# A change to a kernel

A Trainium2 kernel in raw Bass. Each change is traced through the code before it is run; then its result is given, and at the end why.

## The inputs

From the reference program:

~~~python
kernel_name = 'mk_rec_standalone_d1_rec_r8_d6fe87'
~~~

The reference program's inputs, by name, type and shape:

~~~text
r_dense_inputs: float32 [2048, 8]
r_sparse_inputs: int32 [2048, 3]
r_seq_inputs: int32 [2048, 40, 2]
r_item_inputs: int32 [2048, 2]
L0_rec_emb_sparse: float32 [3, 12500, 64]
L0_rec_emb_seq: float32 [2, 12500, 64]
L0_rec_att_W1: float32 [512, 80]
L0_rec_att_b1: float32 [80]
L0_rec_att_W2: float32 [80, 40]
L0_rec_att_b2: float32 [40]
L0_rec_att_Wf: float32 [40, 1]
L0_rec_att_bf: float32 [1]
L0_rec_bn_gamma: float32 [456]
L0_rec_bn_beta: float32 [456]
L0_rec_bn_mean: float32 [456]
L0_rec_bn_var: float32 [456]
L0_rec_ffn_W1: float32 [456, 80]
L0_rec_ffn_b1: float32 [80]
L0_rec_ffn_a1: float32 [80]
L0_rec_ffn_W2: float32 [80, 40]
L0_rec_ffn_b2: float32 [40]
L0_rec_ffn_a2: float32 [40]
L0_rec_out_W: float32 [40, 1]
L0_rec_out_b: float32 [1]
~~~

## The kernel

This version passes the check below. Parts that the changes do not touch are left out, as marked.

~~~python
from contextlib import ExitStack
import concourse.bass as bass
from concourse import mybir
F32 = mybir.dt.float32
I32 = mybir.dt.int32
BF16 = mybir.dt.bfloat16
ALU = mybir.AluOpType
ACT = mybir.ActivationFunctionType
AX = mybir.AxisListType
P = 128
MASKED = -2.0 ** 32 + 1
BN_EPS = 0.001
def build(nc, dense, sparse, seq, item, emb_sparse, emb_seq, att_w1, att_b1, att_w2, att_b2, att_wf, att_bf,
          bn_gamma, bn_beta, bn_mean, bn_var, ffn_w1, ffn_b1, ffn_a1, ffn_w2, ffn_b2, ffn_a2, out_w, out_b, identity, out):
    ROWS, L, NB = seq.shape
    V, E = emb_seq.shape[1:]
    NS, ND = sparse.shape[1], dense.shape[1]
    D = NB * E
    A1, A2 = att_w2.shape
    H1, H2 = ffn_w2.shape
    TILES = ROWS // P
    PAIRS = TILES // 2
    G = 4
    GROUPS = L // G
    N = G * P
    SEQ, NX = L * NB, L * NB + NB
    W = 2 * P
    SHARE = 7
    ROWS_AT = ((0, 1, 2, 3, 4), (5, 6, 7, 8, 9))
    PACE = 5
    USER_AT = 2
    FETCHED = 10
    LANES = P // TILES
    UP = 64
    MP = 3
    LAST = GROUPS - 1
    SD = L - MP
    MC = MP * P
    MK = MP * NB
    VH = V // 2
    CH = -(-VH // P)
    FULL = VH // CH
    SHORT = VH - FULL * CH
    SPLITS = 3
    HOTS = 14
    PER = 5
    AHEAD = 13
    MADE = 16
    RANGES = [(0, 13), (13, 25), (25, 37), (37, 49)]
    PIECES = len(RANGES) * NB
    SLOTS = 3
    assert FULL == P - 1 and 0 < SHORT < CH and (2 * CH) % HOTS == 0 and AHEAD + SHARE * PER + 1 == CH and RANGES[-1][1] == CH and V % 2 == 0 and MP == G - 1
    assert D == P and A2 <= UP and TILES % 2 == 0 and GROUPS % 2 == 0 and GROUPS == 10
    key_rows = nc.dram_tensor("key_rows", (2, (TILES + 1) * MK, P), F32).ap()
    seq_table = emb_seq.rearrange("n v e -> (n v) e")
    sparse_table = emb_sparse.rearrange("n v e -> (n v) e")
    USER, ITEM, DENSE = (0, D), (D, D), (2 * D, ND)
    SPARSE_A, SPARSE_B = (2 * D + ND, 2 * E), (2 * D + ND + 2 * E, (NS - 2) * E)
    CHUNKS = [USER, ITEM, DENSE, SPARSE_A, SPARSE_B]
    ctx = ExitStack()
    with ctx:
        def sb(name, shape, dt=F32):
            return ctx.enter_context(nc.sbuf_tensor(name, shape, dt))
        def ps(name):
            return ctx.enter_context(nc.psum_tensor(name, [P, 512], F32))
        def sem(name):
            return ctx.enter_context(nc.semaphore(name))
        raw = sb("raw", [P, TILES + 1, NX], I32)
        raw_sparse = sb("raw_sparse", [P, TILES, NS], I32)
        idx_sparse = sb("idx_sparse", [P, TILES, NS], I32)
# ... lines 71 to 80 left out
        PIECE = RANGES[0][1] * 2 * E
        staged = [hist[:, 1, k * PIECE:(k + 1) * PIECE].rearrange("p (c e) -> p c e", e=2 * E) for k in range(SLOTS)]
        keys = [sb(f"keys{h}", [P, 2, NB * MC]) for h in range(2)]
        RB, RC = 3, NB * MC // 3
        rel = [sb(f"rel{h}", [P, RB, RC + 8], BF16) for h in range(2)]
        lane = sb("lane", [P, 1], I32)
# ... lines 87 to 92 left out
        sparse_rows = sb("sparse_rows", [P, TILES, NS * E])
        dense_rows = sb("dense_rows", [P, TILES + 1, ND])
        dense_now = sb("dense_now", [P, 2, ND])
        ident = sb("ident", [P, P])
# ... lines 97 to 105 left out
        fw1 = sb("fw1", [P, len(CHUNKS), H1])
        fb1 = sb("fb1", [H1, 1])
        fa1 = sb("fa1", [H1, 1])
        fw2 = sb("fw2", [H1, H2])
        fb2 = sb("fb2", [H2, 1])
        fa2 = sb("fa2", [H2, 1])
        ow = sb("ow", [H2, 1])
        ob = sb("ob", [1, 1])
# ... lines 114 to 123 left out
        KEYS = (TILES + 1) * MK
# ... lines 125 to 138 left out
        part = sb("part", [H1, ROWS])
        x_sparse = pool[:, 0:2 * W].rearrange("p (k w) -> p k w", k=2)
        z1, n1, y1 = (pool[0:H1, (2 + i) * W:(3 + i) * W] for i in range(3))
        z2, n2, y2 = (pool[0:H2, (5 + i) * W:(6 + i) * W] for i in range(3))
        score = pool[0:1, 8 * W:8 * W + ROWS]
        assert 8 * W + ROWS <= spare
        turned = [ps(f"turned{s}") for s in range(2)]
        pre1 = [ps(f"pre1{s}") for s in range(2)]
        mid = ps("mid")
        sums = ps("sums")
        grown = [ps(f"grown{n}") for n in range(NB)]
        pre2, logits = mid[:, 0:N // 2], mid[:, N // 2:N // 2 + L]
# ... lines 151 to 163 left out
        idx_ready = sem("idx_ready")
        idx_step = sem("idx_step")
        items_landed = [sem(f"items_landed{h}") for h in range(2)]
        sparse_fetched = [sem(f"sparse_fetched{p}") for p in range(2)]
        sparse_landed = [sem(f"sparse_landed{p}") for p in range(PAIRS)]
        group_landed = [[sem(f"group{g}_landed{h}") for g in range(GROUPS)] for h in range(2)]
        lane_numbered = sem("lane_numbered")
# ... lines 171 to 206 left out
        rel_ready = sem("rel_ready")
        rel_used = sem("rel_used")
        hot_ready = sem("hot_ready")
        hot_used = sem("hot_used")
        grown_done = sem("grown_done")
        picked_ready = sem("picked_ready")
        rows_turned = sem("rows_turned")
        rows_copied = sem("rows_copied")
        sparse_turned = sem("sparse_turned")
        sparse_copied = sem("sparse_copied")
        part_done = sem("part_done")
        part_ready = sem("part_ready")
        user_turned = sem("user_turned")
        user_copied = sem("user_copied")
        ffn1_done = sem("ffn1_done")
        z1_step = sem("z1_step")
        y1_ready = sem("y1_ready")
        ffn2_done = sem("ffn2_done")
        z2_ready = sem("z2_ready")
        n2_ready = sem("n2_ready")
        y2_ready = sem("y2_ready")
        score_done = sem("score_done")
        score_ready = sem("score_ready")
        def wait(eng, semaphore, count):
            eng.wait_ge(semaphore, count)
            eng.nop(nofuse=True)
        block = ctx.enter_context(nc.Block())
        @block.sync
        def _(sp):
# ... lines 236 to 238 left out
            with nc.allow_non_contiguous_dma(reason="short index rows and vectors by partition"):
# ... lines 240 to 247 left out
                for half in range(2):
                    rows = slice(UP * half, UP * half + A2)
                    sp.dma_start(b2[rows, :], att_b2.rearrange("(p o) -> p o", o=1)).then_inc(att_weights_loaded, 16)
                    sp.dma_start(wf[rows, half:half + 1], att_wf).then_inc(att_weights_loaded, 16)
                sp.dma_start(bf[:, :], att_bf.rearrange("(p o) -> p o", o=1).broadcast_to([P, 1]))\
                    .then_inc(att_weights_loaded, 16)
                sp.dma_start(dense_rows[:, 0:TILES, :], dense.rearrange("(t p) n -> p t n", p=P)).then_inc(ffn_weights_loaded, 16)
                for c, (first, k) in enumerate(CHUNKS):
                    sp.dma_start(fw1[0:k, c, :], ffn_w1[first:first + k, :]).then_inc(ffn_weights_loaded, 16)
                    for v, vector in enumerate((bn_gamma, bn_beta, bn_mean, bn_var)):
                        sp.dma_start(bn[0:k, v, c:c + 1], vector[first:first + k].rearrange("(p o) -> p o", o=1))\
                            .then_inc(ffn_weights_loaded, 16)
                for tile, vector in ((fb1, ffn_b1), (fa1, ffn_a1), (fb2, ffn_b2), (fa2, ffn_a2), (ob, out_b)):
                    sp.dma_start(tile[:, :], vector.rearrange("(p o) -> p o", o=1)).then_inc(ffn_weights_loaded, 16)
                sp.dma_start(fw2[:, :], ffn_w2).then_inc(ffn_weights_loaded, 16)
                sp.dma_start(ow[:, :], out_w).then_inc(ffn_weights_loaded, 16)
                sp.dma_start(raw[:, 1:TILES, SEQ:NX], item_tiles[:, 1:TILES, :]).then_inc(idx_rest_loaded, 16)
                sp.dma_start(raw_sparse[:, :, :], sparse_tiles).then_inc(idx_rest_loaded, 16)
            def load_keys(half, tile):
                for kind in range(2):
                    rows = key_rows[kind, bass.ds(tile * MK, MK), :].rearrange("m b -> (m b)")
                    sp.dma_start(keys[half][:, kind, :], rows.unsqueeze(0).broadcast_to([P, MK * P]))\
                        .then_inc(keys_landed[half], 16)
            taken = [sp.alloc_register(f"row_number{i}") for i in range(FETCHED)]
            halves = sparse_table.rearrange("v (h e) -> v h e", h=2)
            def fetch_rows(first, end):
                for lane in range(first, end):
                    sp.load(taken, idx_sparse[lane:lane + 1, :, :].rearrange("p t n -> p (t n)")[:, 0:FETCHED])
                    for i in range(FETCHED):
                        row = sp.snap(taken[i], min_val=0, max_val=NS * V - 1)
                        tile, n = i // NS, i % NS
                        sp.dma_start(sparse_rows[lane:lane + 1, tile, n * E:(n + 1) * E].rearrange("p (h e) -> p h e", h=2),
                                     halves[bass.ds(row, 1), :, :]).then_inc(sparse_fetched[tile // 2], 16)
            sp.wait_ge(sparse_idx_ready, 1)
            fetch_rows(0, LANES)
            for tile in range(TILES - 1):
                sp.wait_ge(picked_ready, tile + 1)
                if tile + 2 < TILES:
                    load_keys(tile % 2, tile + 2)
                fetch_rows((tile + 1) * LANES, (tile + 2) * LANES)
            sp.wait_ge(score_ready, PAIRS)
            sp.dma_start(out.rearrange("r o -> o r"), score[:, :]).then_inc(stored, 16)
            sp.wait_ge(stored, 16)
        ATT_LOADS = 16 * 8
        FFN_LOADS = 16 * (1 + 5 * len(CHUNKS) + 7)
        @block.gpsimd
        def _(gp):
            def gather(rows, table, index, landed):
                gp.indirect_dma_start(rows, None, table, bass.IndirectOffsetOnAxis(ap=index, axis=0)).then_inc(landed, 16)
            gp.iota(lane[:, :], [[0, 1]], base=0, channel_multiplier=1).then_inc(lane_numbered, 1)
            with gp.Fori(0, PAIRS) as pair:
                for half in range(2):
# ... lines 300 to 322 left out
        def _(pe):
# ... lines 324 to 334 left out
            def turn_user(tile):
                pe.wait_ge(user_ready, tile + 3)
                nc.tensor.transpose(sums[:, 2 * P:3 * P], user[:, :], ident[:, :]).then_inc(user_turned, 1)
            def part_of(tile, half):
                pe.wait_ge(user_copied, tile + 1)
                for c in (1, 2, 0):
                    k = CHUNKS[c][1]
                    last = nc.tensor.matmul(sums[0:H1, 3 * P:4 * P], fw1[0:k, c, :], x[half][0:k, c, :], start=(c == 1),
                                            stop=(c == 0))
                last.then_inc(part_done, 1)
            def grow(tile, half, first, end):
                for c in range(first, end):
                    slot = (half * CH + c) % HOTS
                    for r, (begin, _) in enumerate(RANGES):
                        if c == begin:
                            pe.wait_ge(piece_ready, NB * (r + 1))
                    pe.wait_ge(hot_ready, tile * CH + (c + 1))
                    for n in range(NB):
                        for k in range(SPLITS):
                            last = nc.tensor.matmul(grown[n][:, 0:MC], split[n][:, c, k, :], hot[:, slot, n * MC:(n + 1) * MC],
                                                    start=(c == 0 and k == 0), stop=(c == CH - 1 and k == SPLITS - 1))
                    last.then_inc(hot_used, 1)
            grow(0, 0, 0, AHEAD)
            def body(tile, half, pair, first, last):
                base = tile * GROUPS
                def turn_group(g):
                    pe.wait_ge(group_landed[half][g], 16 * NB * (1 if g == LAST else G) * (pair + 1))
                    for j in range(1 if g == LAST else G):
                        step = g * G + j
                        done = nc.tensor.transpose(turned[g % 2][:, j * P:(j + 1) * P],
                                                   hist[:, half, step * D:(step + 1) * D], ident[:, :])
                    if g == LAST:
                        pe.wait_ge(picked_ready, tile + 1)
                        for n in range(NB):
                            done = nc.tensor.matmul(turned[g % 2][n * E:(n + 1) * E, P:N], fold[:, :], picked[:, n, :],
                                                    start=True, stop=True)
                    done.then_inc(group_turned, 1)
                def turn_rows():
                    for j in range(MP):
                        last = nc.tensor.transpose(turned[0][:, j * P:(j + 1) * P], hist_t[:, LAST % 2, (j + 1) * P:(j + 2) * P],
                                                   ident[:, :])
                    last.then_inc(rows_turned, 1)
                def layer1(g):
                    pe.wait_ge(group_copied, base + (g + 1))
                    nc.tensor.matmul(pre1[g % 2][0:A1, :], w1_hist[:, :], hist_t[:, g % 2, :], start=True, stop=False)
                    pe.wait_ge(product_ready, base + (g + 1))
                    nc.tensor.matmul(pre1[g % 2][0:A1, :], w1_prod, prod_t[:, g % 2, :], start=False, stop=True)\
                        .then_inc(layer1_done, 1)
                def layer2(g):
                    pe.wait_ge(hidden1_ready, base + (g + 1))
                    for k in range(2):
                        last = nc.tensor.matmul(pre2[UP * k:UP * (k + 1), :], w2[:, :],
                                                hidden1[:, g % 2, k * N // 2:(k + 1) * N // 2], start=True, stop=True)
                    last.then_inc(layer2_done, 1)
                def logits_of(g):
                    pe.wait_ge(hidden2_ready, base + (g + 1))
                    for j in range(2):
                        last = nc.tensor.matmul(logits[:, g * G + 2 * j:g * G + 2 * j + 2],
                                                hidden2[:, j * P:(j + 1) * P], wf[:, :], start=True, stop=True)
                    return last
# ... lines 395 to 398 left out
                nc.tensor.transpose(mid[:, 0:P], items[:, half, :], ident[:, :])
                nc.tensor.transpose(mid[0:ND, P:2 * P], dense_now[:, half, :], ident[:, :]).then_inc(item_turned, 1)
                if not first:
                    pe.wait_ge(rows_copied, tile)
                turn_group(0)
                pe.wait_ge(item_copied, tile + 1)
                nc.tensor.matmul(mid[0:A1, 0:P], w1_item[:, :], item_t[:, :], start=True, stop=True).then_inc(item_part_done, 1)
                for g in range(GROUPS):
                    if g < SHARE:
# ... lines 408 to 411 left out
                        ends = [at + 2, at + 4, at + PER]
                    else:
                        at, to, other, ends = 0, tile, half, [0, 0, 0]
                    if g < LAST:
                        turn_group(g + 1)
                    grow(to, other, at, ends[0])
                    layer1(g)
# ... lines 419 to 440 left out
                    body(pair * 2 + half, half, pair, False, False)
            for half in range(2):
                body(TILES - 2 + half, half, PAIRS - 1, False, half == 1)
            def turn_sparse(p):
                fetched = min(max(FETCHED - 2 * NS * p, 0), 2 * NS)
                if fetched > 0:
                    pe.wait_ge(sparse_fetched[p], 16 * P * fetched)
                if fetched < 2 * NS:
                    pe.wait_ge(sparse_landed[p], 16 * (2 * NS - fetched))
                for h in range(2):
                    rows = sparse_rows[:, 2 * p + h, :]
                    nc.tensor.transpose(turned[1][:, h * P:(h + 1) * P], rows[:, 0:2 * E], ident[:, :])
                    last = nc.tensor.transpose(turned[1][0:SPARSE_B[1], W + h * P:W + (h + 1) * P], rows[:, 2 * E:NS * E],
                                               ident[:, :])
                last.then_inc(sparse_turned, 1)
            def ffn1(p):
                pe.wait_ge(sparse_copied, p + 1)
                nc.tensor.matmul(pre1[0][0:H1, 0:W], fw1[:, 3, :], x_sparse[:, 0, :], start=True, stop=False)
                nc.tensor.matmul(pre1[0][0:H1, 0:W], fw1[0:SPARSE_B[1], 4, :], x_sparse[0:SPARSE_B[1], 1, :], start=False,
                                 stop=True).then_inc(ffn1_done, 1)
            def ffn2(p):
                pe.wait_ge(y1_ready, p + 1)
                nc.tensor.matmul(pre2[0:H2, 0:W], fw2[:, :], y1[:, :], start=True, stop=True).then_inc(ffn2_done, 1)
            def output(p):
                pe.wait_ge(y2_ready, p + 1)
                if p > 0:
                    pe.wait_ge(score_ready, p)
                nc.tensor.matmul(pre1[1][0:1, 0:W], ow[:, :], y2[:, :], start=True, stop=True).then_inc(score_done, 1)
            pe.wait_ge(softmax_step, TILES * 2)
            for p in range(PAIRS):
                turn_sparse(p)
                if p > 0:
                    ffn2(p - 1)
                ffn1(p)
                if p > 0:
                    output(p - 1)
                if p == USER_AT:
                    turn_user(TILES - 1)
# ... lines 479 to 483 left out
        def _(act):
            act.sem_inc(rows_copied, 1)
            def relate(half):
                return nc.scalar.activation(rel[half][:, :, 0:RC], keys[half][:, 0, :].rearrange("p (a b) -> p a b", a=RB),
                                            ACT.Identity, bias=lane_key[:, :])
            def load_piece(q):
                n, (first, end), k = q % NB, RANGES[q // NB], q % SLOTS
                body = emb_seq[n, 0:2 * FULL * CH, :].rearrange("(p c) e -> p (c e)", c=2 * CH)
                act.dma_start(staged[k][0:112, 0:end - first, :], body[0:112, first * 2 * E:end * 2 * E]).then_inc(piece_landed[k], 16)
                act.dma_start(staged[k][112:FULL, 0:end - first, :], body[112:FULL, first * 2 * E:end * 2 * E])\
                    .then_inc(piece_landed[k], 16)
                held = min(end, SHORT) - first
                if held > 0:
                    tail = emb_seq[n, 2 * (FULL * CH + first):2 * (FULL * CH + first + held), :].rearrange("c e -> (c e)").unsqueeze(0)
                    act.dma_start(staged[k][FULL:P, 0:held, :], tail).then_inc(piece_landed[k], 16)
            landed = [0] * SLOTS
            def split_high(q):
                n, (first, end), k = q % NB, RANGES[q // NB], q % SLOTS
                landed[k] += 16 * (3 if first < SHORT else 2)
                act.wait_ge(piece_landed[k], landed[k])
                nc.scalar.copy(split[n][:, first:end, 0, :], staged[k][:, 0:end - first, :]).then_inc(high_ready, 1)
            def split_middle(q):
                n, (first, end), k = q % NB, RANGES[q // NB], q % SLOTS
                act.wait_ge(rest_ready, q + 1)
                nc.scalar.copy(split[n][:, first:end, 1, :], staged[k][:, 0:end - first, :]).then_inc(middle_ready, 1)
                if q + SLOTS < PIECES:
                    act.wait_ge(piece_ready, q + 1)
                    load_piece(q + SLOTS)
            def load_keys(half, tile):
                for kind in range(2):
                    rows = key_rows[kind, tile * MK:(tile + 1) * MK, :].rearrange("m b -> (m b)")
                    act.dma_start(keys[half][:, kind, :], rows.unsqueeze(0).broadcast_to([P, MK * P]))\
                        .then_inc(keys_landed[half], 16)
# ... lines 517 to 539 left out
            act.wait_ge(padded, 1)
            nc.scalar.activation(std[:, :], bn[:, 3, :], ACT.Sqrt, bias=eps[:, :]).then_inc(std_ready, 1)
            act.wait_ge(bn_ready, 1)
            def normalised(to, c, region):
                k = CHUNKS[c][1]
                return nc.scalar.activation(to, region, ACT.Identity, scale=bn_scale[0:k, c:c + 1],
                                            bias=bn_shift[0:k, c:c + 1])
            def final_user(tile, half):
                act.wait_ge(user_turned, tile + 1)
                normalised(x[half][:, 0, :], 0, sums[:, 2 * P:3 * P]).then_inc(user_copied, 1)
            def final_part(tile):
                wait(act, part_done, tile + 1)
                nc.scalar.activation(part[:, bass.ds(tile * P, P)], sums[0:H1, 3 * P:4 * P], ACT.Identity, bias=fb1[:, :])\
                    .then_inc(part_ready, 1)
            def weigh(tile):
                act.preload_act_table(ACT.Exp)
                act.wait_ge(max_ready, tile + 1)
                nc.scalar.activation(weight[:, :], logit[:, :], ACT.Exp, bias=neg_max[:, :], accum_out=total[:, :])\
                    .then_inc(weights_ready, 1)
                act.preload_act_table(ACT.Sigmoid)
            def body(tile, half, pair, first, last):
                base = tile * GROUPS
                def copy_group(g, slot):
                    act.wait_ge(group_turned, base + (g + 1))
                    nc.scalar.copy(hist_t[:, slot, :], turned[slot][:, :]).then_inc(group_copied, 1)
                def sigmoid1(g, slot):
                    act.wait_ge(item_added, base + (g + 1))
                    nc.scalar.activation(hidden1[:, slot, :], pre1[slot][0:A1, :], ACT.Sigmoid).then_inc(hidden1_ready, 1)
                def sigmoid2(g):
                    act.wait_ge(layer2_done, base + (g + 1))
                    nc.scalar.activation(hidden2[:, :], pre2[:, :], ACT.Sigmoid, bias=b2[:, :])\
                        .then_inc(hidden2_ready, 1)
                act.wait_ge(item_turned, tile + 1)
                nc.scalar.copy(item_t[:, :], mid[:, 0:P])
                normalised(x[half][:, 1, :], 1, mid[:, 0:P])
                normalised(x[half][0:ND, 2, :], 2, mid[0:ND, P:2 * P]).then_inc(item_copied, 1)
                copy_group(0, 0)
                act.wait_ge(item_part_done, tile + 1)
                nc.scalar.activation(item_part[:, :], mid[0:A1, 0:P], ACT.Identity, bias=b1[:, :]).then_inc(item_part_ready, 1)
                for g in range(GROUPS):
                    if g >= 2:
                        sigmoid2(g - 2)
                    if g < LAST:
                        copy_group(g + 1, (g + 1) % 2)
                    if not first and g == 0:
                        weigh(tile - 1)
                    sigmoid1(g, g % 2)
                    if not first and g == len(ROWS_AT):
                        final_user(tile - 1, 1 - half)
                    if not first and g == len(ROWS_AT) + 1:
                        final_part(tile - 1)
                    if g == 3 and not last:
                        act.wait_ge(keys_landed[1 - half], 32 * (pair + (1 + half)))
                        act.wait_ge(rel_used, tile + 1)
                        relate(1 - half).then_inc(rel_ready, 1)
                act.wait_ge(rows_turned, tile + 1)
                nc.scalar.copy(hist[:, half, SD * D:L * D], turned[0][:, 0:MC]).then_inc(rows_copied, 1)
                sigmoid2(LAST - 1)
                sigmoid2(LAST)
# ... lines 599 to 603 left out
            for half in range(2):
                body(TILES - 2 + half, half, PAIRS - 1, False, half == 1)
            weigh(TILES - 1)
            def copy_sparse(p):
                act.wait_ge(sparse_turned, p + 1)
                k = SPARSE_B[1]
                normalised(x_sparse[:, 0, :], 3, turned[1][:, 0:W])
                normalised(x_sparse[0:k, 1, :], 4, turned[1][0:k, W:2 * W]).then_inc(sparse_copied, 1)
            def add_bias2(p):
                act.wait_ge(ffn2_done, p + 1)
                nc.scalar.activation(z2[:, :], pre2[0:H2, 0:W], ACT.Identity, bias=fb2[:, :]).then_inc(z2_ready, 1)
            def score_of(p):
                act.wait_ge(score_done, p + 1)
                nc.scalar.activation(score[:, p * W:(p + 1) * W], pre1[1][0:1, 0:W], ACT.Sigmoid, bias=ob[:, :])\
                    .then_inc(score_ready, 1)
            for p in range(PAIRS):
                copy_sparse(p)
                if p > 0:
                    add_bias2(p - 1)
                    score_of(p - 1)
                if p == USER_AT:
# ... lines 625 to 630 left out
        def _(dve):
            def clear(k):
                nc.vector.memset(staged[k][3 * P // 4:P, :, :], 0.0).then_inc(table_cleared, 1)
# ... lines 634 to 649 left out
            def row_numbers(tile, half):
                before = tile * 3
                nc.vector.tensor_scalar(wrap[:, :], raw[:, tile, :], 0.0, float(V), ALU.is_lt, ALU.mult).then_inc(idx_step, 1)
                dve.wait_ge(idx_step, before + 1)
                nc.vector.tensor_tensor(wrap[:, :], wrap[:, :], raw[:, tile, :], ALU.add).then_inc(idx_step, 1)
                dve.wait_ge(idx_step, before + 2)
                nc.vector.tensor_scalar(wrap[:, :], wrap[:, :], 0.0, float(V - 1), ALU.max, ALU.min).then_inc(idx_step, 1)
                dve.wait_ge(idx_step, before + 3)
                nc.vector.tensor_tensor(idx[half][:, :], wrap[:, :], table_start[:, :], ALU.add).then_inc(idx_ready, 1)
                nc.vector.tensor_scalar(masked[half][:, :].rearrange("p (g j k) -> p g j k", j=2, k=2),
                                        raw[:, tile, 0:SEQ:NB].rearrange("p (g k j) -> p g j k", k=2, j=2),
                                        0.0, None, ALU.is_equal)
# ... lines 662 to 665 left out
            def rest(q):
                n, (first, end), k = q % NB, RANGES[q // NB], q % SLOTS
                dve.wait_ge(high_ready, q + 1)
                whole = staged[k][:, 0:end - first, :]
                nc.vector.tensor_tensor(whole, whole, split[n][:, first:end, 0, :], ALU.subtract).then_inc(rest_ready, 1)
            def low(q):
                n, (first, end), k = q % NB, RANGES[q // NB], q % SLOTS
                dve.wait_ge(middle_ready, q + 1)
                nc.vector.tensor_tensor(split[n][:, first:end, 2, :], staged[k][:, 0:end - first, :], split[n][:, first:end, 1, :],
                                        ALU.subtract).then_inc(piece_ready, 1)
            def heat(tile, half, first, end):
                for c in range(first, end):
                    slot = (half * CH + c) % HOTS
                    dve.wait_ge(hot_used, tile * CH + (c + 1))
                    last = nc.vector.tensor_scalar(hot[:, slot, :], rel[half][:, :, 0:RC], float(c), None, ALU.is_equal)
                    last.then_inc(hot_ready, 1)
                if first < end == CH:
                    dve.wait_ge(hot_ready, tile * CH + CH)
                    dve.sem_inc(rel_used, 1)
# ... lines 685 to 696 left out
            def key_done(instruction):
                key_steps[0] += 1
                instruction.then_inc(key_step, 1)
                dve.wait_ge(key_step, key_steps[0])
# ... lines 701 to 722 left out
            def settled(instruction):
                steps[0] += 1
                instruction.then_inc(bn_step, 1)
                dve.wait_ge(bn_step, steps[0])
# ... lines 727 to 751 left out
            def add_group(tile, half, g):
                before = tile * L + 2 * L
                for k in range(G):
                    row = hist[:, half, (g * G + k) * D:(g * G + k + 1) * D]
                    column = g * G + k // 2 + 2 * (k % 2)
                    by = weight[:, column:column + 1]
                    acc = odd_acc if k % 2 else even_acc
                    if g == 0 and k < 2:
                        nc.vector.tensor_scalar(acc, row, by, None, ALU.mult).then_inc(sum_step, 1)
                    else:
                        dve.wait_ge(sum_step, before + (g * G + k - 1))
                        nc.vector.scalar_tensor_tensor(acc, row, by, acc, ALU.mult, ALU.add).then_inc(sum_step, 1)
            def user_row(tile):
                dve.wait_ge(sum_step, tile * L + 3 * L)
                nc.vector.tensor_scalar(odd_sum[:, :], odd_acc, inv_total[:, :], None, ALU.mult).then_inc(user_step, 1)
                dve.wait_ge(user_step, tile + 1)
                nc.vector.scalar_tensor_tensor(user[:, :], even_acc, inv_total[:, :], odd_sum[:, :], ALU.mult, ALU.add)\
                    .then_inc(user_ready, 1)
            def add_rows(tile, half, step):
                if step == 0:
                    wait(dve, weights_ready, tile + 1)
                    nc.vector.reciprocal(inv_total[:, :], total[:, :])
                for g in ROWS_AT[step]:
                    if g == LAST:
                        dve.wait_ge(rows_copied, tile + 1)
                    add_group(tile, half, g)
                if step == len(ROWS_AT) - 1:
                    user_row(tile)
            def body(tile, half, pair, first, last):
                base = tile * GROUPS
                def product(g, slot):
                    dve.wait_ge(group_copied, base + (g + 1))
                    nc.vector.tensor_tensor(prod_t[:, slot, :].rearrange("p (l b) -> p l b", b=P),
                                            turned[slot][:, :].rearrange("p (l b) -> p l b", b=P),
                                            item_t[:, :].unsqueeze(1).broadcast_to([P, G, P]), ALU.mult)\
                        .then_inc(product_ready, 1)
                def add_item(g, slot):
                    dve.wait_ge(layer1_done, base + (g + 1))
                    columns = pre1[slot][0:A1, :].rearrange("p (l b) -> p l b", b=P)
                    nc.vector.tensor_tensor(columns, columns, item_part[:, :].unsqueeze(1).broadcast_to([A1, G, P]),
                                            ALU.add).then_inc(item_added, 1)
                def pick():
                    dve.wait_ge(hot_used, tile * CH + (CH + HOTS))
                    for n in range(NB):
                        last = nc.vector.scalar_tensor_tensor(picked[:, n, :], keys[half][:, 1, n * MC:(n + 1) * MC],
                                                              upper[:, :], grown[n][:, 0:MC], ALU.is_equal, ALU.mult)
                    last.then_inc(picked_ready, 1)
                row_numbers(tile + 1, 1 - half)
                nc.vector.tensor_copy(dense_now[:, 1 - half, :], dense_rows[:, tile + 1, :]).then_inc(dense_ready, 1)
                wait(dve, item_copied, tile + 1)
                product(0, 0)
                for g in range(GROUPS):
                    if g < SHARE:
                        first_hot, to, other = MADE + g * PER, tile, half
                        ends = [min(CH, first_hot + 3), min(CH, first_hot + PER)]
                        first_hot = min(CH, first_hot)
                    elif last:
                        first_hot, to, other, ends = 0, tile, half, [0, 0]
                    elif g == SHARE:
                        first_hot, to, other, ends = 0, tile + 1, 1 - half, [0, 4]
                    else:
                        first_hot, to, other = 4 + (g - SHARE - 1) * 5, tile + 1, 1 - half
                        ends = [first_hot + 3, first_hot + 5]
                    if g < LAST:
                        product(g + 1, (g + 1) % 2)
                    if g == SHARE:
                        pick()
                        if not last:
                            dve.wait_ge(rel_ready, tile + 2)
                    heat(to, other, first_hot, ends[0])
                    if g == 0:
                        wait(dve, item_part_ready, tile + 1)
                    add_item(g, g % 2)
                    heat(to, other, ends[0], ends[1])
                    if not first and g < len(ROWS_AT):
                        add_rows(tile - 1, 1 - half, g)
                    if first and g == 1:
                        sparse_numbers()
                if not last:
                    heat(tile + 1, 1 - half, 14, MADE)
                dve.wait_ge(logits_done, tile + 1)
                nc.vector.tensor_scalar(logit[:, :], logits, bf[:, :], None, ALU.add).then_inc(softmax_step, 1)
                wait(dve, softmax_step, tile * 2 + 1)
                nc.vector.copy_predicated(logit[:, :], masked[half][:, :], masked_logit[:, :]).then_inc(softmax_step, 1)
                dve.wait_ge(softmax_step, tile * 2 + 2)
                nc.vector.tensor_reduce(neg_max[:, :], logit[:, :], AX.X, ALU.max, negate=True).then_inc(max_ready, 1)
            heat(0, 0, AHEAD, MADE)
            dve.wait_ge(idx_rest_loaded, 32)
# ... lines 840 to 843 left out
                    body(pair * 2 + half, half, pair, False, False)
            for half in range(2):
                body(TILES - 2 + half, half, PAIRS - 1, False, half == 1)
            def prelu1(p):
                dve.wait_ge(ffn1_done, p + 1)
                dve.wait_ge(part_ready, 2 * p + 2)
                nc.vector.tensor_tensor(z1[:, :], pre1[0][0:H1, 0:W], part[:, p * W:(p + 1) * W], ALU.add).then_inc(z1_step, 1)
                dve.wait_ge(z1_step, 2 * p + 1)
                nc.vector.tensor_scalar(n1[:, :], z1[:, :], 0.0, fa1[:, :], ALU.min, ALU.mult).then_inc(z1_step, 1)
                dve.wait_ge(z1_step, 2 * p + 2)
                nc.vector.scalar_tensor_tensor(y1[:, :], z1[:, :], 0.0, n1[:, :], ALU.max, ALU.add).then_inc(y1_ready, 1)
            def prelu2(p):
                dve.wait_ge(z2_ready, p + 1)
                nc.vector.tensor_scalar(n2[:, :], z2[:, :], 0.0, fa2[:, :], ALU.min, ALU.mult).then_inc(n2_ready, 1)
                dve.wait_ge(n2_ready, p + 1)
                nc.vector.scalar_tensor_tensor(y2[:, :], z2[:, :], 0.0, n2[:, :], ALU.max, ALU.add).then_inc(y2_ready, 1)
            for step in range(len(ROWS_AT)):
                add_rows(TILES - 1, 1, step)
                if step > 0:
                    prelu2(step - 1)
                prelu1(step)
            for p in range(len(ROWS_AT), PAIRS):
                prelu2(p - 1)
                prelu1(p)
            prelu2(PAIRS - 1)
INPUTS = ["r_dense_inputs", "r_sparse_inputs", "r_seq_inputs", "r_item_inputs", "L0_rec_emb_sparse", "L0_rec_emb_seq",
# ... lines 870 to 872 left out
def kernel(**inputs):
# ... lines 874 to 879 left out
    for name in INPUTS:
        a = _np.ascontiguousarray(inputs[name])
        arrays[f"in_{name}_dram"] = a
        args.append(nc.dram_tensor(f"in_{name}_dram", a.shape, _mybir.dt.from_np(a.dtype), kind="ExternalInput").ap())
    arrays["identity_dram"] = _np.eye(128, dtype=_np.float32)
    args.append(nc.dram_tensor("identity_dram", (128, 128), _mybir.dt.float32, kind="ExternalInput").ap())
    rows = inputs["r_dense_inputs"].shape[0]
    args.append(nc.dram_tensor("out_0_dram", (rows, 1), _mybir.dt.float32, kind="ExternalOutput").ap())
# ... lines 888 to 891 left out
~~~

## The check

Each version is built for the chip and then run in the instruction-level simulator with its race detector on. The run must end, and the outputs must be finite and agree with the reference within bounds. A version can fail by a data race, a semaphore race, a deadlock, NaN or inf, wrong values, a read of memory that it has not written, or a refusal by the build. The simulator fills memory that was never written with NaN and refuses most reads of bytes that still belong to an earlier tile.

## Change 1, to the kernel above

~~~diff
--- before.py
+++ after.py
@@ -28,9 +28,9 @@
     SHARE = 7
     ROWS_AT = ((0, 1, 2, 3, 4), (5, 6, 7, 8, 9))
     PACE = 5
-    USER_AT = 2
-    FETCHED = 10
-    LANES = P // TILES
+    USER_AT = 4
+    FETCHED = 20
+    SOONER = 3
     UP = 64
     MP = 3
     LAST = GROUPS - 1
@@ -164,7 +164,7 @@
         idx_ready = sem("idx_ready")
         idx_step = sem("idx_step")
         items_landed = [sem(f"items_landed{h}") for h in range(2)]
-        sparse_fetched = [sem(f"sparse_fetched{p}") for p in range(2)]
+        sparse_fetched = [sem(f"sparse_fetched{p}") for p in range(-(-FETCHED // (2 * NS)))]
         sparse_landed = [sem(f"sparse_landed{p}") for p in range(PAIRS)]
         group_landed = [[sem(f"group{g}_landed{h}") for g in range(GROUPS)] for h in range(2)]
         lane_numbered = sem("lane_numbered")
@@ -268,23 +268,26 @@
                     rows = key_rows[kind, bass.ds(tile * MK, MK), :].rearrange("m b -> (m b)")
                     sp.dma_start(keys[half][:, kind, :], rows.unsqueeze(0).broadcast_to([P, MK * P]))\
                         .then_inc(keys_landed[half], 16)
-            taken = [sp.alloc_register(f"row_number{i}") for i in range(FETCHED)]
+            taken = [sp.alloc_register(f"row_number{i}") for i in range(2 * NS)]
             halves = sparse_table.rearrange("v (h e) -> v h e", h=2)
-            def fetch_rows(first, end):
-                for lane in range(first, end):
-                    sp.load(taken, idx_sparse[lane:lane + 1, :, :].rearrange("p t n -> p (t n)")[:, 0:FETCHED])
-                    for i in range(FETCHED):
+            lanes = [(first, lane) for first in range(0, FETCHED, 2 * NS) for lane in range(P)]
+            def fetch_rows(stage):
+                for first, lane in lanes[stage * len(lanes) // TILES:(stage + 1) * len(lanes) // TILES]:
+                    count = min(2 * NS, FETCHED - first)
+                    numbers = idx_sparse[lane:lane + 1, :, :].rearrange("p t n -> p (t n)")
+                    sp.load(taken[0:count], numbers[:, first:first + count])
+                    for i in range(count):
                         row = sp.snap(taken[i], min_val=0, max_val=NS * V - 1)
-                        tile, n = i // NS, i % NS
+                        tile, n = (first + i) // NS, i % NS
                         sp.dma_start(sparse_rows[lane:lane + 1, tile, n * E:(n + 1) * E].rearrange("p (h e) -> p h e", h=2),
                                      halves[bass.ds(row, 1), :, :]).then_inc(sparse_fetched[tile // 2], 16)
             sp.wait_ge(sparse_idx_ready, 1)
-            fetch_rows(0, LANES)
+            fetch_rows(0)
             for tile in range(TILES - 1):
                 sp.wait_ge(picked_ready, tile + 1)
                 if tile + 2 < TILES:
                     load_keys(tile % 2, tile + 2)
-                fetch_rows((tile + 1) * LANES, (tile + 2) * LANES)
+                fetch_rows(tile + 1)
             sp.wait_ge(score_ready, PAIRS)
             sp.dma_start(out.rearrange("r o -> o r"), score[:, :]).then_inc(stored, 16)
             sp.wait_ge(stored, 16)
@@ -354,6 +357,46 @@
                             last = nc.tensor.matmul(grown[n][:, 0:MC], split[n][:, c, k, :], hot[:, slot, n * MC:(n + 1) * MC],
                                                     start=(c == 0 and k == 0), stop=(c == CH - 1 and k == SPLITS - 1))
                     last.then_inc(hot_used, 1)
+            def turn_sparse(p):
+                fetched = min(max(FETCHED - 2 * NS * p, 0), 2 * NS)
+                if fetched > 0:
+                    pe.wait_ge(sparse_fetched[p], 16 * P * fetched)
+                if fetched < 2 * NS:
+                    pe.wait_ge(sparse_landed[p], 16 * (2 * NS - fetched))
+                for h in range(2):
+                    rows = sparse_rows[:, 2 * p + h, :]
+                    nc.tensor.transpose(grown[0][:, h * P:(h + 1) * P], rows[:, 0:2 * E], ident[:, :])
+                    last = nc.tensor.transpose(grown[0][0:SPARSE_B[1], W + h * P:W + (h + 1) * P], rows[:, 2 * E:NS * E],
+                                               ident[:, :])
+                last.then_inc(sparse_turned, 1)
+            def ffn1(p):
+                pe.wait_ge(sparse_copied, p + 1)
+                nc.tensor.matmul(grown[1][0:H1, 0:W], fw1[:, 3, :], x_sparse[:, 0, :], start=True, stop=False)
+                nc.tensor.matmul(grown[1][0:H1, 0:W], fw1[0:SPARSE_B[1], 4, :], x_sparse[0:SPARSE_B[1], 1, :], start=False,
+                                 stop=True).then_inc(ffn1_done, 1)
+            def ffn2(p):
+                pe.wait_ge(y1_ready, p + 1)
+                if 0 < p < SOONER:
+                    pe.wait_ge(score_ready, p)
+                to = sums if p < SOONER else mid
+                nc.tensor.matmul(to[0:H2, 0:W], fw2[:, :], y1[:, :], start=True, stop=True).then_inc(ffn2_done, 1)
+            def output(p):
+                pe.wait_ge(y2_ready, p + 1)
+                if p > 0:
+                    pe.wait_ge(score_ready, p)
+                to = sums[0:1, W:2 * W] if p < SOONER else pre1[1][0:1, 0:W]
+                nc.tensor.matmul(to, ow[:, :], y2[:, :], start=True, stop=True).then_inc(score_done, 1)
+            def sooner_rounds():
+                pe.wait_ge(part_ready, TILES - 1)
+                for p in range(SOONER):
+                    turn_sparse(p)
+                    if p > 0:
+                        ffn2(p - 1)
+                    ffn1(p)
+                    if p > 0:
+                        output(p - 1)
+                ffn2(SOONER - 1)
+                output(SOONER - 1)
             grow(0, 0, 0, AHEAD)
             def body(tile, half, pair, first, last):
                 base = tile * GROUPS
@@ -412,6 +455,8 @@
                         ends = [at + 2, at + 4, at + PER]
                     else:
                         at, to, other, ends = 0, tile, half, [0, 0, 0]
+                    if last and g == SHARE:
+                        sooner_rounds()
                     if g < LAST:
                         turn_group(g + 1)
                     grow(to, other, at, ends[0])
@@ -441,38 +486,13 @@
                     body(pair * 2 + half, half, pair, False, False)
             for half in range(2):
                 body(TILES - 2 + half, half, PAIRS - 1, False, half == 1)
-            def turn_sparse(p):
-                fetched = min(max(FETCHED - 2 * NS * p, 0), 2 * NS)
-                if fetched > 0:
-                    pe.wait_ge(sparse_fetched[p], 16 * P * fetched)
-                if fetched < 2 * NS:
-                    pe.wait_ge(sparse_landed[p], 16 * (2 * NS - fetched))
-                for h in range(2):
-                    rows = sparse_rows[:, 2 * p + h, :]
-                    nc.tensor.transpose(turned[1][:, h * P:(h + 1) * P], rows[:, 0:2 * E], ident[:, :])
-                    last = nc.tensor.transpose(turned[1][0:SPARSE_B[1], W + h * P:W + (h + 1) * P], rows[:, 2 * E:NS * E],
-                                               ident[:, :])
-                last.then_inc(sparse_turned, 1)
-            def ffn1(p):
-                pe.wait_ge(sparse_copied, p + 1)
-                nc.tensor.matmul(pre1[0][0:H1, 0:W], fw1[:, 3, :], x_sparse[:, 0, :], start=True, stop=False)
-                nc.tensor.matmul(pre1[0][0:H1, 0:W], fw1[0:SPARSE_B[1], 4, :], x_sparse[0:SPARSE_B[1], 1, :], start=False,
-                                 stop=True).then_inc(ffn1_done, 1)
-            def ffn2(p):
-                pe.wait_ge(y1_ready, p + 1)
-                nc.tensor.matmul(pre2[0:H2, 0:W], fw2[:, :], y1[:, :], start=True, stop=True).then_inc(ffn2_done, 1)
-            def output(p):
-                pe.wait_ge(y2_ready, p + 1)
-                if p > 0:
-                    pe.wait_ge(score_ready, p)
-                nc.tensor.matmul(pre1[1][0:1, 0:W], ow[:, :], y2[:, :], start=True, stop=True).then_inc(score_done, 1)
             pe.wait_ge(softmax_step, TILES * 2)
-            for p in range(PAIRS):
+            for p in range(SOONER, PAIRS):
                 turn_sparse(p)
-                if p > 0:
+                if p > SOONER:
                     ffn2(p - 1)
                 ffn1(p)
-                if p > 0:
+                if p > SOONER:
                     output(p - 1)
                 if p == USER_AT:
                     turn_user(TILES - 1)
@@ -557,6 +577,26 @@
                 nc.scalar.activation(weight[:, :], logit[:, :], ACT.Exp, bias=neg_max[:, :], accum_out=total[:, :])\
                     .then_inc(weights_ready, 1)
                 act.preload_act_table(ACT.Sigmoid)
+            def copy_sparse(p):
+                act.wait_ge(sparse_turned, p + 1)
+                k = SPARSE_B[1]
+                normalised(x_sparse[:, 0, :], 3, grown[0][:, 0:W])
+                normalised(x_sparse[0:k, 1, :], 4, grown[0][0:k, W:2 * W]).then_inc(sparse_copied, 1)
+            def add_bias2(p):
+                act.wait_ge(ffn2_done, p + 1)
+                nc.scalar.activation(z2[:, :], (sums if p < SOONER else mid)[0:H2, 0:W], ACT.Identity, bias=fb2[:, :]).then_inc(z2_ready, 1)
+            def score_of(p):
+                act.wait_ge(score_done, p + 1)
+                nc.scalar.activation(score[:, p * W:(p + 1) * W], sums[0:1, W:2 * W] if p < SOONER else pre1[1][0:1, 0:W], ACT.Sigmoid, bias=ob[:, :])\
+                    .then_inc(score_ready, 1)
+            def sooner_rounds():
+                for p in range(SOONER):
+                    copy_sparse(p)
+                    if p > 0:
+                        add_bias2(p - 1)
+                        score_of(p - 1)
+                add_bias2(SOONER - 1)
+                score_of(SOONER - 1)
             def body(tile, half, pair, first, last):
                 base = tile * GROUPS
                 def copy_group(g, slot):
@@ -579,6 +619,8 @@
                 for g in range(GROUPS):
                     if g >= 2:
                         sigmoid2(g - 2)
+                    if last and g == SHARE:
+                        sooner_rounds()
                     if g < LAST:
                         copy_group(g + 1, (g + 1) % 2)
                     if not first and g == 0:
@@ -604,21 +646,9 @@
             for half in range(2):
                 body(TILES - 2 + half, half, PAIRS - 1, False, half == 1)
             weigh(TILES - 1)
-            def copy_sparse(p):
-                act.wait_ge(sparse_turned, p + 1)
-                k = SPARSE_B[1]
-                normalised(x_sparse[:, 0, :], 3, turned[1][:, 0:W])
-                normalised(x_sparse[0:k, 1, :], 4, turned[1][0:k, W:2 * W]).then_inc(sparse_copied, 1)
-            def add_bias2(p):
-                act.wait_ge(ffn2_done, p + 1)
-                nc.scalar.activation(z2[:, :], pre2[0:H2, 0:W], ACT.Identity, bias=fb2[:, :]).then_inc(z2_ready, 1)
-            def score_of(p):
-                act.wait_ge(score_done, p + 1)
-                nc.scalar.activation(score[:, p * W:(p + 1) * W], pre1[1][0:1, 0:W], ACT.Sigmoid, bias=ob[:, :])\
-                    .then_inc(score_ready, 1)
-            for p in range(PAIRS):
+            for p in range(SOONER, PAIRS):
                 copy_sparse(p)
-                if p > 0:
+                if p > SOONER:
                     add_bias2(p - 1)
                     score_of(p - 1)
                 if p == USER_AT:
@@ -777,6 +807,25 @@
                     add_group(tile, half, g)
                 if step == len(ROWS_AT) - 1:
                     user_row(tile)
+            def prelu1(p):
+                dve.wait_ge(ffn1_done, p + 1)
+                dve.wait_ge(part_ready, 2 * p + 2)
+                nc.vector.tensor_tensor(z1[:, :], grown[1][0:H1, 0:W], part[:, p * W:(p + 1) * W], ALU.add).then_inc(z1_step, 1)
+                dve.wait_ge(z1_step, 2 * p + 1)
+                nc.vector.tensor_scalar(n1[:, :], z1[:, :], 0.0, fa1[:, :], ALU.min, ALU.mult).then_inc(z1_step, 1)
+                dve.wait_ge(z1_step, 2 * p + 2)
+                nc.vector.scalar_tensor_tensor(y1[:, :], z1[:, :], 0.0, n1[:, :], ALU.max, ALU.add).then_inc(y1_ready, 1)
+            def prelu2(p):
+                dve.wait_ge(z2_ready, p + 1)
+                nc.vector.tensor_scalar(n2[:, :], z2[:, :], 0.0, fa2[:, :], ALU.min, ALU.mult).then_inc(n2_ready, 1)
+                dve.wait_ge(n2_ready, p + 1)
+                nc.vector.scalar_tensor_tensor(y2[:, :], z2[:, :], 0.0, n2[:, :], ALU.max, ALU.add).then_inc(y2_ready, 1)
+            def sooner_rounds():
+                for p in range(SOONER):
+                    if p > 0:
+                        prelu2(p - 1)
+                    prelu1(p)
+                prelu2(SOONER - 1)
             def body(tile, half, pair, first, last):
                 base = tile * GROUPS
                 def product(g, slot):
@@ -812,12 +861,14 @@
                     else:
                         first_hot, to, other = 4 + (g - SHARE - 1) * 5, tile + 1, 1 - half
                         ends = [first_hot + 3, first_hot + 5]
+                    if last and g == SHARE:
+                        pick()
+                        sooner_rounds()
                     if g < LAST:
                         product(g + 1, (g + 1) % 2)
-                    if g == SHARE:
+                    if g == SHARE and not last:
                         pick()
-                        if not last:
-                            dve.wait_ge(rel_ready, tile + 2)
+                        dve.wait_ge(rel_ready, tile + 2)
                     heat(to, other, first_hot, ends[0])
                     if g == 0:
                         wait(dve, item_part_ready, tile + 1)
@@ -844,25 +895,12 @@
                     body(pair * 2 + half, half, pair, False, False)
             for half in range(2):
                 body(TILES - 2 + half, half, PAIRS - 1, False, half == 1)
-            def prelu1(p):
-                dve.wait_ge(ffn1_done, p + 1)
-                dve.wait_ge(part_ready, 2 * p + 2)
-                nc.vector.tensor_tensor(z1[:, :], pre1[0][0:H1, 0:W], part[:, p * W:(p + 1) * W], ALU.add).then_inc(z1_step, 1)
-                dve.wait_ge(z1_step, 2 * p + 1)
-                nc.vector.tensor_scalar(n1[:, :], z1[:, :], 0.0, fa1[:, :], ALU.min, ALU.mult).then_inc(z1_step, 1)
-                dve.wait_ge(z1_step, 2 * p + 2)
-                nc.vector.scalar_tensor_tensor(y1[:, :], z1[:, :], 0.0, n1[:, :], ALU.max, ALU.add).then_inc(y1_ready, 1)
-            def prelu2(p):
-                dve.wait_ge(z2_ready, p + 1)
-                nc.vector.tensor_scalar(n2[:, :], z2[:, :], 0.0, fa2[:, :], ALU.min, ALU.mult).then_inc(n2_ready, 1)
-                dve.wait_ge(n2_ready, p + 1)
-                nc.vector.scalar_tensor_tensor(y2[:, :], z2[:, :], 0.0, n2[:, :], ALU.max, ALU.add).then_inc(y2_ready, 1)
             for step in range(len(ROWS_AT)):
                 add_rows(TILES - 1, 1, step)
                 if step > 0:
-                    prelu2(step - 1)
-                prelu1(step)
-            for p in range(len(ROWS_AT), PAIRS):
+                    prelu2(SOONER + step - 1)
+                prelu1(SOONER + step)
+            for p in range(SOONER + len(ROWS_AT), PAIRS):
                 prelu2(p - 1)
                 prelu1(p)
             prelu2(PAIRS - 1)
~~~

### Trace

1. Hunks in order.
- Constants: `USER_AT` 2→4, `FETCHED` 10→20, `LANES` goes, `SOONER = 3` comes.
- `sparse_fetched`: length becomes ceil(FETCHED/(2·NS)).
- SP: `taken` holds 2·NS registers, and `fetch_rows(stage)` walks a list of (first, lane).
- PE: `turn_sparse`, `ffn1`, `ffn2` and `output` move before `body`. They now use `grown[0]`, `grown[1]`, `sums` or `mid`, and `pre1[1]`. New `sooner_rounds` waits on `part_ready`.
- PE body: calls it at `last and g == SHARE`, before `turn_group(8)`. The tail loop starts at 3.
- ACT: its helpers move with the same banks. `sooner_rounds` comes after `sigmoid2(5)` and before `copy_group(8)`. The tail starts at 3.
- DVE: `prelu1` and `prelu2` move, with `grown[1]` as source. In the last tile `pick()` then `sooner_rounds()` come before `product(8)`. The tail starts at 3.

2. Sizes. `fw1[:, 3, :]` multiplies a chunk of 2E rows on all 128 partitions, so E=64 and NB=2. `SPARSE_B` is (NS-2)·E ≤ 128. The old pair of `sparse_fetched` semaphores for 10 columns fits NS=4, so 2·NS=8. The old `LANES = P // TILES` had to cover all 128 lanes, so TILES divides 128. `USER_AT = 4` needs at least 6 pairs, so TILES=16 and PAIRS=8 is the natural reading. W=256, CH=49, GROUPS=10, LAST=9.

3. SP fetch. `lanes` has first in 0, 8, 16 times 128 lanes, 384 entries, 24 per stage. Stage 0 takes indices 0–23, stage 5 ends at 143, stage 15 takes 360–383. Counts are 8, 8, 4. For first=8, i=0: tile 2, n=0. For first=16, i=3: tile 4, n=3. `first` is a multiple of NS, so `n = i % NS` is right. `sparse_fetched[0]` and `[1]` reach 16·128·8 = 16384, `[2]` reaches 8192. `turn_sparse(2)` waits 16·P·4 = 8192 plus `sparse_landed[2]` at 16·4. These agree. The increments on `sparse_landed` are on Pool lines left out, so whether they follow `FETCHED` cannot be traced here.

4. Does the SP stage order starve the rounds? Stage 15 runs after `sp.wait_ge(picked_ready, tile + 1)` with tile=14, that is picked_ready ≥ 15. That is tile 14's pick, which precedes the last body's. No cycle arises.

5. Deadlock at the new call. At PE g=7, all grows of tile 15 are issued (c up to 49 by g=6). DVE's `pick()` waits for `hot_used` at 15·49+63, met by those grows. ACT comes in after `sigmoid2(5)`, needing layer2 of group 5; the PE line issuing it is left out, but the passing pipeline lets ACT run it ahead of `copy_group(8)`. The rounds then chain: `sparse_turned` → `sparse_copied` → `ffn1_done` → `y1_ready` → `ffn2_done` → `z2_ready` → `y2_ready` → `score_done`. `part_ready` up to 6 is reached long before. No circular wait shows.

6. Bank `sums`. `ffn2(p<3)` writes columns 0–255 and `output` writes 256–511. Does PE collide with an ACT read in the bank? `ffn2(1)` waits score_ready 1, `ffn2(2)` waits 2, and `output(p)` waits y2_ready p+1, which follows z2's read. The opening wait `part_ready, TILES - 1` covers `final_part(14)`, the last reader of columns 384–511. At p=4, `turn_user` follows `output(3)`, which waited score_ready 3, so `score_of(2)` has finished. Closed on the visible users.

7. Reuse inside `grown`. `turn_sparse(1)` follows `ffn1(0)`, which waited `sparse_copied` 1, so ACT's reads of `grown[0]` are over. `ffn1(1)` follows `ffn2(0)`, which waited `y1_ready` 1, so DVE's z1 read of `grown[1]` is over. In the tail, `ffn1(3)` follows `ffn2(2)` with y1_ready 3. Closed between rounds.

8. First entry into `grown`: who still reads it? `pick()` on DVE reads `grown[n][:, 0:MC]`, columns 0–383 of both banks, for tile 15:
`nc.vector.scalar_tensor_tensor(picked[:, n, :], ..., grown[n][:, 0:MC], ...)`, and its last instruction increments `picked_ready` to 16. The new first writer is `nc.tensor.transpose(grown[0][:, h * P:(h + 1) * P], ...)` on PE, columns 0–255, alternating over `h` with a second transpose on columns 256–511. Which wait of PE before it carries DVE past `pick()`?

9. PE's candidates, one by one.
- `pe.wait_ge(part_ready, TILES - 1)`: value 15 is set by ACT's `final_part(14)` at g=3 of the last body. DVE's pick comes at g=7. No order.
- `sparse_fetched[0]` at 16384: filled by SP in stages 0–5. No order with tile 15's pick.
- `picked_ready` at 16: waited only in `turn_group(LAST)`, called at PE g=8, after `sooner_rounds`.
- `product_ready` and `layer1(6)`: product(6) and product(7) are before pick on DVE; `product(8)` now follows it.
- `hidden1_ready` up to group 6 comes through `add_item(6)`, also before pick.
- `hot_ready` for c=48: `heat` at DVE g=6 or earlier, before pick. In other tiles, grows of tile+1 were held behind pick by `hot_ready`, as `heat(tile + 1, ...)` stands after `pick()`; in the last tile there are no such heats.

So the transposes hang on nothing after pick.

10. Could the timing still be safe? DVE's pick starts on the last `hot_used` from PE. PE needs no more than its own later instructions before reaching `sooner_rounds`, and two 384-column DVE reads follow that `hot_used`. Reader and writer run side by side on the bank. Pages: the Trainium skill's PSUM page says that a TensorE write with a VectorE read on one bank and quadrant at once raises a collision and returns wrong data, and that semaphores must guard by bank. A delay from `layer1` and other PE work is not an order. The remaining PE lines of the loop are partly left out; but a wait for pick there would make the one in `turn_group(LAST)` redundant, and DVE could raise it only at g=7.

11. `ffn1(0)` into `grown[1]` waits `sparse_copied` 1 from ACT, which comes from `sparse_turned`, PE again. DVE's pick is not in that chain either, so the same gap holds for the second bank. DVE's `prelu1(0)` does come after pick, so only the first round is exposed.

12. `pool`: x_sparse, z1 and the rest are now written before the last three groups. What `pool` overlays is left out. ACT's first write follows `sparse_turned`, behind all grows on PE, which covers `hot` or `split` if they are below it; nothing more can be said.

13. Tail of DVE: steps give prelu1(3), then user_row, prelu2(3), prelu1(4), then p=5..7. PE at p=4 runs turn_user after output(3), which needs prelu2(3). prelu1(5) needs part_ready 12 only; prelu1(7) needs 16, met after p=4. Closed.

14. Weighing: counts, deadlock and later bank reuse close. The first round's writes of `grown[0]` and `grown[1]` are ordered with `pick()`'s reads by no printed line, and that lack holds on every schedule. A race report on PSUM is the forecast, ahead of any wrong value that it might cause.

Verdict before the run: it fails with a data race (chance of passing: 8 in 100).

### Result

The version failed with a data race.

~~~text
PsumBankConflict: PSUM bank conflict (core 0): DVE READ(grown0) and the earlier PE WRITE(grown0) both use PSUM bank 6, partitions 0-31, and nothing orders them: the earlier instruction is PE instruction #6416 and engine DVE is only synchronized with PE instructions through #6412.
Prior Instruction I-22479 :  PE Matmult out=[dt.float32@grown0_set+384:[[512, 64], [1, 128]]] in=[dt.float32@ident_set:[[128, 128], [1, 128]], dt.float32@sparse_rows_set+320:[[3072, 128], [1, 64]]] start_tensor_calc=True stop_tensor_calc=True is_transpose=True tile_size=(128, 64) tile_position=(0, 0)  update:S[sparse_turned]++1
Current Instruction I-25349 : DVE TensorScalarPtr wait:S[hot_used]>=798 out=[dt.float32@picked_set:[[768, 128], [1, 384]]] in=[dt.float32@keys1_set+768:[[1536, 128], [1, 384]], dt.float32@upper_set:[[1, 128], [1, 1]], dt.float32@grown0_set:[[512, 128], [1, 384]]] op0=AluOpType.is_equal reverse0=False op1=AluOpType.mult reverse1=False apply_transpose=False is_tensor_scalar_addr=False is_scalar_tensor_tensor=True is_tensor_tensor_scan=False negate_second_output=False 
~~~

## Trying a fix

Steps 8 to 11 found this: PE #6416 is the `sparse_turned` transpose into `grown0` columns 384-511, and the DVE read at `hot_used` 798 is `pick()` of tile 15. Their columns differ, but bank 6 is shared. One `picked_ready` wait before the rounds guards both `grown` banks.

~~~diff
--- before.py
+++ after.py
@@ -389,4 +389,5 @@
             def sooner_rounds():
                 pe.wait_ge(part_ready, TILES - 1)
+                pe.wait_ge(picked_ready, TILES)
                 for p in range(SOONER):
                     turn_sparse(p)
~~~

Count 16 of `picked_ready` comes from the last read in `pick()`, so PE first writes `grown[0]` and `grown[1]` after both reads. No cycle shows: `pick()` needs only the grows of tile 15, issued by g=6, and stands before DVE's `sooner_rounds`. What remains open is the storage under `pool`, now written earlier, and the Pool lines left out; either could show a second fault. Chance of passing: 82 in 100.

The patched version passed the check.

The run confirms that the patch cures the reported fault and ends with right outputs; the patched version was not run on a chip. It gives up an overlap of the first transposes with `pick()`. The run shows no second place that needs mending. The forecast's "needs only the grows of tile 15" is too narrow: DVE reaches `pick()` only after `add_item(6)`, which waits for `layer1_done`; PE issues that before the rounds.

## Why change 1 failed

The deciding rule, one bank and quadrant for two engines only when ordered, comes from the Trainium skill's PSUM page. That page measures a TensorE write overlapping a VectorE read as an error with wrong data, so a run on the chip would go wrong if the two overlap. Before the change `turn_sparse` used `turned[1]`; on the printed lines only `grow` wrote `grown`, its next-tile chunks held by `hot_ready` behind the pick.

The trace in hindsight. The forecast before the run was right. Steps 8 and 9 decided it. Step 2 is false: "so 2·NS=8"; the message's stride 3072 = 16·192 and offset 320 = 192 + 128 give E=64, NS=3, so 6. Step 3 then errs: "384 entries, 24 per stage" is 512 and 32, and "Counts are 8, 8, 4" is 6, 6, 6, 2; "16384" is 12288; `turn_sparse(2)` waits 12288 and has no `sparse_landed` wait. Its `first` values, stage indices, tile examples and 8192 come from the same mistake. Step 9's "stages 0–5" is 0–3. Step 11's "only the first round is exposed" is false: `turn_sparse(1)` stands behind the `sparse_copied` 1 wait of `ffn1(0)`, not behind pick; the `y1_ready` wait of `ffn2(0)` is the first one behind pick. Step 14 also names only the first round's writes. Steps 3, 5, 12 and 13 rest partly on left-out lines; the patched version's pass settles what they left open for the simulator alone. Step 10's doubt about left-out PE lines is settled by the message, which finds no order.

To carry over. When a change moves work onto a PSUM bank and quadrant that another engine still uses, find the wait, or chain of waits, that puts the first new access after the last old one, and check every access up to the first such wait.
